# A change to a kernel

A Trainium2 kernel in raw Bass. Each change is traced through the code before it is run; then its result is given, and at the end why.

## The inputs

The reference program's inputs, by name, type and shape:

~~~text
x: float32 [64, 128, 128]
adj: float32 [64, 128, 128]
L0_gnn_w_se: float32 [3, 128]
L0_gnn_b_se: float32 [3]
L0_gnn_conv1_w: float32 [128, 128, 1]
L0_gnn_bn1_g: float32 [128]
L0_gnn_bn1_b: float32 [128]
L0_gnn_bn1_m: float32 [128]
L0_gnn_bn1_v: float32 [128]
L0_gnn_conv2_w: float32 [128, 128, 17]
L0_gnn_bn2_g: float32 [128]
L0_gnn_bn2_b: float32 [128]
L0_gnn_bn2_m: float32 [128]
L0_gnn_bn2_v: float32 [128]
L0_gnn_w_msg: float32 [128, 128]
L0_gnn_b_msg: float32 [128]
L0_gnn_w_ih: float32 [384, 256]
L0_gnn_b_ih: float32 [384]
L0_gnn_w_hh: float32 [384, 128]
L0_gnn_b_hh: float32 [384]
L1_gnn_weight: float32 [128, 128]
L1_gnn_bias: float32 [128]
~~~

## The kernel

This version passes the check below. Lines that stand in the diff are not repeated here, as marked.

~~~python
import concourse.bass as bass
from concourse import mybir
from contextlib import ExitStack
F32 = mybir.dt.float32
F32R = mybir.dt.float32r
ALU = mybir.AluOpType
ACT = mybir.ActivationFunctionType
B, N, D = 64, 128, 128
GG = 4
W = GG * N
NG = B // GG
TAPS = 17
PAD = TAPS // 2
EPS = 1e-5
SE = 9
# ... lines 16 to 22 stand in the diff
        def sb(name, shape, dt=F32):
            return ctx.enter_context(nc.sbuf_tensor(name, shape, dt))
        def pb(name):
            return ctx.enter_context(nc.psum_tensor(name, [128, 512], F32))
        def sem(name):
            return ctx.enter_context(nc.semaphore(name))
        x_all = sb("x_all", [128, B * D])
        adj_all = sb("adj_all", [128, B * N])
        vec = sb("vec", [128, NV])
# ... lines 32 to 41 stand in the diff
        w_msg = early[:, 2 * D:3 * D]
        w_l1 = late[:, 0:D]
        msg_bias = late[:, D:D + W]
        l1_bias = late[:, D + W:D + 2 * W]
        neg_half = sb("neg_half", [128, GG])
        bn_var = sb("bn_var", [128, 2])
        bn_rs = sb("bn_rs", [128, 2])
# ... lines 49 to 54 stand in the diff
        st1 = sb("st1", [128, GG, 6])
        mv1 = sb("mv1", [128, GG, 2])
        ve1 = sb("ve1", [128, GG])
        rs1 = sb("rs1", [128, GG])
        hn = sb("hn", [128, W])
        hT = [sb(f"hT{i}", [128, W]) for i in range(2)]
# ... lines 61 to 69 stand in the diff
        right = sb("right", [SE, W])
        expd = sb("expd", [128, W])
        attT = sb("attT", [128, W])
        msg_t = sb("msg_t", [128, W])
# ... lines 74 to 90 stand in the diff
        st2 = sb("st2", [128, GG, 6])
        mv2 = sb("mv2", [128, GG, 2])
        ve2 = sb("ve2", [128, GG])
        rs2 = sb("rs2", [128, GG])
        hn2 = sb("hn2", [128, W])
        h2 = sb("h2", [128, W])
        uT = sb("uT", [128, W])
# ... lines 98 to 104 stand in the diff
        vec_loaded, early_loaded, conv_loaded, gate_loaded, late_loaded = map(
            sem, ("vec_loaded", "early_loaded", "conv_loaded", "gate_loaded", "late_loaded"))
        stored = sem("stored")
        waits_carried = [sem(f"waits_carried_{e}") for e in ("dve", "pool")]
# ... lines 109 to 128 stand in the diff
        def have(eng, s, n):
            if not isinstance(n, int) or n > 0:
                eng.wait_ge(s, n)
        def carry(eng):
            eng.sem_inc(waits_carried[eng is nc.gpsimd], 1)
        def steps(eng, step, first=-2):
            for t in range(first, 2):
                step(t, t // 2, t % 2)
            with eng.Fori(1, NG // 2 - 1) as u:
                step(2 * u, u, 0)
                step(2 * u + 1, u, 1)
            for t in range(NG - 2, NG + 1):
                step(t, t // 2, t % 2)
        def live(t, k=0):
            return not isinstance(t, int) or 0 <= t + k < NG
        def cols(g):
            return bass.ds(g * W, W)
        def graph(g, j):
            return bass.ds(g * W + j * N, N)
        def loaded(eng, pair, u, par, k):
            eng.wait_ge(pair[(par + k) % 2], 16 * (u + (par + k) // 2 + 1))
        block = ctx.enter_context(nc.Block())
        @block.sync
        def _(sp):
# ... lines 153 to 160 stand in the diff
                loaded(sp, adj_loaded, u, par, 2)
                sp.dma_start(x_all[:, cols(t + 4)], x_in[:, cols(t + 4)]).then_inc(x_loaded[par], 16)
                sp.dma_start(adj_all[:, cols(t + 4)], adj_in[:, cols(t + 4)]).then_inc(adj_loaded[par], 16)
            def step(t, u, par):
                if live(t, 4) and not (isinstance(t, int) and t + 4 < 2):
                    load(t, u, par)
                if live(t, -1):
                    sp.wait_ge(out_set, t)
# ... lines 169 to 174 stand in the diff
            for t in range(NG - 4, NG + 1):
                step(t, t // 2, t % 2)
            sp.wait_ge(stored, 16 * NG)
        @block.tensor
        def _(pe):
            def split_product(acc, w_hi, w_lo, m_hi, m_lo, start, stop):
# ... lines 181 to 191 stand in the diff
                return split_product(acc[:], gate_hi[:, w], gate_lo[:, w], m_hi[:], m_lo[:], start, stop)
# ... lines 193 to 198 stand in the diff
                    have(pe, hn_set, a + 1)
                    have(pe, nlo_set, a)
                    for j in range(GG):
                        last = pe.transpose(pF[:, j * N:(j + 1) * N], hn[:, j * N:(j + 1) * N], ident[:])
# ... lines 203 to 229 stand in the diff
                if live(t, 1):
                    have(pe, sy_set, a + 1)
                    for j in range(GG):
                        last = pe.matmul(pF[:, j * N:(j + 1) * N], hT[other][:, j * N:(j + 1) * N], w_msg,
# ... lines 234 to 240 stand in the diff
                    for j in range(GG):
                        last = pe.matmul(pF[:, j * N:(j + 1) * N], left[:, j * N:(j + 1) * N],
                                         right[:, j * N:(j + 1) * N], start=True, stop=True)
                    last.then_inc(dist_done, 1)
                if live(t):
                    if isinstance(t, int) and t == 0:
                        pe.wait_ge(gate_split, 1)
                    have(pe, v_set, g)
                    have(pe, tz_set, g)
                    gate_part(pN, 2, 2, h_hi[par], h_lo[par], True, True)
                    gate_part(pR, 2, 0, h_hi[par], h_lo[par], True, False)
                    gate_part(pZ, 2, 1, h_hi[par], h_lo[par], True, False)
                    have(pe, nlo_set, g + 1)
                    gate_part(pR, 1, 0, n_hi[par], n_lo[par], False, False)
                    gate_part(pZ, 1, 1, n_hi[par], n_lo[par], False, False)
                    gate_part(pI, 1, 2, n_hi[par], n_lo[par], True, False)
                if live(t, -1):
                    have(pe, h2_set, d + 1)
                    for j in range(GG):
                        last = pe.matmul(pH[:, j * N:(j + 1) * N], h2[:, j * N:(j + 1) * N],
                                         adj_all[:, graph(d, j)], start=True, stop=True)
                    last.then_inc(uT_done, 1)
                if live(t):
                    have(pe, xclo_set, g + 1)
                    gate_part(pR, 0, 0, xc_hi, xc_lo, False, True)
                    gate_part(pZ, 0, 1, xc_hi, xc_lo, False, True)
                    gate_part(pI, 0, 2, xc_hi, xc_lo, False, True).then_inc(gates_done, 1)
                if live(t, 1):
                    have(pe, att_set, a + 1)
                    have(pe, msg_set, a + 1)
                    for j in range(GG):
                        last = pe.matmul(pF[:, j * N:(j + 1) * N], msg[:, j * N:(j + 1) * N],
                                         attT[:, j * N:(j + 1) * N], start=True, stop=True)
                    last.then_inc(nmp_done, 1)
                if live(t, -1):
                    have(pe, uT_set, d + 1)
                    if isinstance(t, int) and t == 1:
                        pe.wait_ge(late_loaded, 16)
                    for j in range(GG):
                        last = pe.matmul(pH[:, j * N:(j + 1) * N], uT[:, j * N:(j + 1) * N], w_l1,
                                         start=True, stop=True)
                    last.then_inc(l1_done, 1)
            steps(pe, step)
        @block.scalar
        def _(act):
            act.dma_start(vec[:], vec_in).then_inc(vec_loaded, 16)
            act.dma_start(adj_all[:, 0:W], adj_in[:, 0:W]).then_inc(adj_loaded[0], 16)
            act.dma_start(adj_all[:, W:2 * W], adj_in[:, W:2 * W]).then_inc(adj_loaded[1], 16)
            act.dma_start(late[:], late_in).then_inc(late_loaded, 16)
            act.wait_ge(vecs_set, 1)
# ... lines 291 to 318 stand in the diff
                    act.activation(h2[:], hn2[:], ACT.Relu).then_inc(h2_set, 1)
                if live(t, 1):
                    have(act, dist_done, a + 1)
                    have(act, att_set, a)
                    act.activation(expd[:], pF[:], ACT.Exp, scale=-1.0).then_inc(exp_set, 1)
                if live(t, -1):
# ... lines 325 to 333 stand in the diff
            dve.memset(neg_half[:], -0.5).then_inc(half_set, 1)
            dve.wait_ge(vec_loaded, 16)
            dve.tensor_scalar(bn_var[:, 0:1], vec[:, V_V1:V_V1 + 1], EPS, None, ALU.add)
            dve.tensor_scalar(bn_var[:, 1:2], vec[:, V_V2:V_V2 + 1], EPS, None, ALU.add).then_inc(var_set, 1)
            dve.tensor_tensor(rz_s[:], vec[:, V_IR:V_IZ + 1], vec[:, V_HR:V_HZ + 1], ALU.add).then_inc(rzs_set, 1)
            dve.wait_ge(bnrs_set, 1)
            dve.tensor_tensor(bn_a[:, 0:1], bn_rs[:, 0:1], vec[:, V_G1:V_G1 + 1], ALU.mult)
            dve.tensor_tensor(bn_a[:, 1:2], bn_rs[:, 1:2], vec[:, V_G2:V_G2 + 1], ALU.mult).then_inc(bna_set, 1)
            dve.wait_ge(bna_set, 1)
            dve.tensor_tensor(bn_t[:, 0:1], bn_a[:, 0:1], vec[:, V_M1:V_M1 + 1], ALU.mult)
            dve.tensor_tensor(bn_t[:, 1:2], bn_a[:, 1:2], vec[:, V_M2:V_M2 + 1], ALU.mult).then_inc(bnt_set, 1)
            dve.wait_ge(bnt_set, 1)
            dve.tensor_tensor(bn_b[:, 0:1], vec[:, V_B1:V_B1 + 1], bn_t[:, 0:1], ALU.subtract)
# ... lines 347 to 360 stand in the diff
                loaded(dve, x_loaded, u, par, 2)
                for j in range(GG):
                    last = dve.bn_stats(st1[:, j, :], x_all[:, graph(b, j)])
                last.then_inc(st1_set, 1)
                have(dve, st1_set, b + 1)
                carry(dve)
                for j in range(GG):
                    last = dve.bn_aggr(mv1[:, j, :], st1[:, j, :])
                last.then_inc(mv1_set, 1)
                have(dve, mv1_set, b + 1)
                dve.tensor_scalar(ve1[:], mv1[:, :, 1], EPS, None, ALU.add).then_inc(ve1_set, 1)
            def apply1(t):
                b = t + 2
                have(dve, rs1_set, b + 1)
                have(dve, hT_placed, b)
                for j in range(GG):
                    last = dve.tensor_scalar(hn[:, j * N:(j + 1) * N], x_all[:, graph(b, j)], mv1[:, j, 0:1],
                                             rs1[:, j:j + 1], ALU.subtract, ALU.mult)
                last.then_inc(hn_set, 1)
# ... lines 380 to 395 stand in the diff
                    apply1(t)
# ... lines 397 to 415 stand in the diff
                    last.then_inc(st2_set, 1)
                    have(dve, st2_set, d + 1)
                    carry(dve)
                    for j in range(GG):
                        last = dve.bn_aggr(mv2[:, j, :], st2[:, j, :])
                    last.then_inc(mv2_set, 1)
                    have(dve, mv2_set, d + 1)
                    dve.tensor_scalar(ve2[:], mv2[:, :, 1], EPS, None, ALU.add).then_inc(ve2_set, 1)
                if live(t, 1):
                    if isinstance(t, int) and t == -1:
                        dve.wait_ge(late_loaded, 16)
                    have(dve, msg_done, a + 1)
                    have(dve, msg_set, a)
                    dve.tensor_tensor(msg_t[:], pF[:], msg_bias, ALU.add).then_inc(msgt_set, 1)
                if live(t, -1):
                    have(dve, rs2_set, d + 1)
                    have(dve, h2_set, d)
                    for j in range(GG):
                        last = dve.tensor_scalar(hn2[:, j * N:(j + 1) * N], x1[:, j * N:(j + 1) * N],
# ... lines 435 to 443 stand in the diff
                    dve.tensor_scalar(xc_hi[:], ct[:], 0.0, None, ALU.max).then_inc(xchi_set, 1)
                    have(dve, xchi_set, g + 1)
                    dve.scalar_tensor_tensor(xc_lo[:], ct[:], 0.0, xc_hi[:].bitcast(F32), ALU.max, ALU.subtract)\
                       .then_inc(xclo_set, 1)
                if live(t, 1):
                    loaded(dve, adj_loaded, u, par, 1)
                    have(dve, exp_set, a + 1)
                    have(dve, nmp_done, a)
                    dve.tensor_tensor(attT[:], expd[:], adj_all[:, cols(a)], ALU.mult).then_inc(att_set, 1)
# ... lines 453 to 467 stand in the diff
            pool.memset(ident[:], 0.0).then_inc(ident_zero, 1)
            pool.wait_ge(ident_zero, 1)
            pool.affine_select(out=ident[:], in_=ident[:], compare_op=ALU.not_equal, fill=1.0, base=0,
                               pattern=[[-1, 128]], channel_multiplier=1).then_inc(ident_set, 1)
            pool.wait_ge(half_set, 1)
            pool.wait_ge(var_set, 1)
# ... lines 474 to 522 stand in the diff
                    pool.tensor_tensor(x1b[:], x1[:], l1_bias, ALU.add).then_inc(x1b_set, 1)
            steps(pool, step)
def kernel(**inputs):
    import numpy as np
    import concourse.bacc as bacc
    from concourse.bass_utils import run_bass_kernel_spmd
    p = {k: np.asarray(v) for k, v in inputs.items()}
    f = {k.removeprefix("L0_gnn_"): v for k, v in p.items()}
    one, zero = np.ones(3, np.float32), np.zeros(3, np.float32)
    gap = np.zeros(SE2 - SE, np.float32)
    tail = np.zeros(128 - SE2 - SE, np.float32)
    b_se, w_se = f["b_se"], f["w_se"].T
    zw = np.zeros((D, 3), np.float32)
    se_x = np.concatenate([b_se, b_se, one, gap, b_se, one, b_se, tail])
    se_t = np.concatenate([one, b_se, one, gap, -2 * one, one, b_se, tail])
    se_a = np.concatenate([zero, one, zero, gap, zero, zero, one, tail])
    w_s = np.concatenate([w_se, w_se, zw, np.zeros((D, SE2 - SE), np.float32), w_se, zw, w_se,
                          np.zeros((D, 128 - SE2 - SE), np.float32)], axis=1)
    vec = np.stack([f["bn1_g"], f["bn1_b"], f["bn1_m"], f["bn1_v"], f["bn2_g"], f["bn2_b"], f["bn2_m"], f["bn2_v"],
                    *f["b_ih"].reshape(3, D), *f["b_hh"].reshape(3, D), se_x, se_t, se_a], axis=1)
    rows = lambda b: np.broadcast_to(np.tile(b, GG), (128, W))
    arrays = {
        "x_in": p["x"].transpose(1, 0, 2).reshape(N, B * D),
# ... lines 546 to 552 stand in the diff
    arrays = {k: np.ascontiguousarray(a) for k, a in arrays.items()}
    nc = bacc.Bacc("TRN2", target_bir_lowering=False, num_devices=1)
    args = [nc.dram_tensor(k, a.shape, F32, kind="ExternalInput").ap() for k, a in arrays.items()]
    out = nc.dram_tensor("out", (N, B * D), F32, kind="ExternalOutput").ap()
    gnn_kernel(nc, *args, out)
    r = run_bass_kernel_spmd(nc, [arrays], core_ids=[0])
    return r.results[0]["out"].reshape(N, B, D).transpose(1, 0, 2)
~~~

## The check

Each version is built for the chip and then run in the instruction-level simulator with its race detector on. The run must end, and the outputs must be finite and agree with the reference within bounds. A version can fail by a data race, a semaphore race, a deadlock, NaN or inf, wrong values, a read of memory that it has not written, or a refusal by the build. The simulator fills memory that was never written with NaN and refuses most reads of bytes that still belong to an earlier tile. The race detector takes semaphore waits and drains, with what follows from them, as order. Queue order serves between TensorE's matmuls and transposes, except in the row-tile case below; on another engine it does not order a compute instruction's write after an earlier compute instruction's read, whatever the distance. It also counts as data races, when nothing orders them, two engines on one PSUM bank and 32-partition quadrant, reads included; two matmuls from different row tiles of one tiling mode into one bank and quadrant; and two Pool instructions in which different Q7 cores both read or both write the same 16 partitions, the cores being counted from each operand's start partition. A wait on an engine's compute instruction covers its earlier compute instructions. Most reads of SBUF or PSUM bytes last written under another tensor's name are refused, padding included.

## Change 1, to the kernel above

~~~diff
--- before.py
+++ after.py
@@ -16,7 +16,11 @@
 SE2 = 32
 V_G1, V_B1, V_M1, V_V1, V_G2, V_B2, V_M2, V_V2, V_IR, V_IZ, V_IN, V_HR, V_HZ, V_HN, V_SX, V_ST, V_SA = range(17)
 NV = 17
-CHUNKS = ((0, 5), (5, 9), (9, 13), (13, 17))
+HALF = N // 2
+TE, TO = (TAPS + 1) // 2, TAPS // 2
+HA = HALF + 2
+PW = HALF + TE + 2
+PE0, PO0 = PAD // 2, PAD // 2 + 1
 def gnn_kernel(nc, x_in, adj_in, vec_in, early_in, conv_in, gate_in, late_in, out):
     ctx = ExitStack()
     with ctx:
@@ -32,10 +36,10 @@
         early = sb("early", [128, 3 * D])
         early_hi = sb("early_hi", [128, 2 * D], F32R)
         early_lo = sb("early_lo", [128, 2 * D], F32R)
-        conv = sb("conv", [128, TAPS * D])
-        conv_hi = sb("conv_hi", [128, TAPS * D], F32R)
-        conv_lo = sb("conv_lo", [128, TAPS * D], F32R)
-        gate = conv[:, 0:9 * D]
+        conv = x_all[:, B * D - (TAPS + TO) * D:]
+        conv_hi = sb("conv_hi", [128, (TAPS + TO) * D], F32R)
+        conv_lo = sb("conv_lo", [128, (TAPS + TO) * D], F32R)
+        gate = x_all[:, B * D - (TAPS + TO + 9) * D:B * D - (TAPS + TO) * D]
         gate_hi = sb("gate_hi", [128, 9 * D], F32R)
         gate_lo = sb("gate_lo", [128, 9 * D], F32R)
         late = sb("late", [128, D + 2 * W])
@@ -49,6 +53,7 @@
         bn_a = sb("bn_a", [128, 2])
         bn_t = sb("bn_t", [128, 2])
         bn_b = sb("bn_b", [128, 2])
+        neg_a2 = sb("neg_a2", [128, 1])
         rz_s = sb("rz_s", [128, 2])
         rz_b = sb("rz_b", [128, 2])
         hn_b = sb("hn_b", [128, 1])
@@ -61,9 +66,9 @@
         hTb = [sb(f"hTb{i}", [128, W]) for i in range(2)]
         h_hi = [sb(f"h_hi{i}", [128, W], F32R) for i in range(2)]
         h_lo = [sb(f"h_lo{i}", [128, W], F32R) for i in range(2)]
-        c1 = sb("c1", [128, GG, N])
-        c1_hi = [sb(f"c1_hi{i}", [128, GG, N + 2 * PAD], F32R) for i in range(2)]
-        c1_lo = [sb(f"c1_lo{i}", [128, GG, N + 2 * PAD], F32R) for i in range(2)]
+        c1 = sb("c1", [128, 3, GG, PW])
+        c1_hi = [sb(f"c1_hi{i}", [128, 3, GG, PW], F32R) for i in range(2)]
+        c1_lo = [sb(f"c1_lo{i}", [128, 3, GG, PW], F32R) for i in range(2)]
         sx = sb("sx", [SE2 + SE, W])
         sy = sb("sy", [SE2 + SE, W])
         left = sb("left", [SE, W])
@@ -74,17 +79,21 @@
         msg = sb("msg", [128, W])
         n_hi = [sb(f"n_hi{i}", [128, W], F32R) for i in range(2)]
         n_lo = [sb(f"n_lo{i}", [128, W], F32R) for i in range(2)]
+        A2 = sb("A2", [128, GG, HA])
+        base_e = sb("base_e", [128, GG, HALF])
+        base_o = sb("base_o", [128, GG, HALF])
+        odd = sb("odd", [128, GG, HALF])
         ct = sb("ct", [128, W])
         xc_hi = sb("xc_hi", [128, W], F32R)
         xc_lo = sb("xc_lo", [128, W], F32R)
         tr = sb("tr", [128, W])
         tz = sb("tz", [128, W])
         ghn = sb("ghn", [128, W])
-        u = sb("u", [128, W])
+        rh = sb("rh", [128, W])
         v = sb("v", [128, W])
         nn = sb("nn", [128, W])
-        dif = sb("dif", [128, W])
-        zw = sb("zw", [128, W])
+        zh = sb("zh", [128, W])
+        zn = sb("zn", [128, W])
         oT = sb("oT", [128, W])
         x1 = sb("x1", [128, W])
         x1b = sb("x1b", [128, W])
@@ -98,7 +107,7 @@
         ident = sb("ident", [128, 128])
         pF = pb("pF")
         pH = pb("pH")
-        pC = pb("pC")
+        pA, pBC = pb("pA"), pb("pBC")
         pR, pZ, pI, pN = pb("pR"), pb("pZ"), pb("pI"), pb("pN")
         x_loaded = [sem(f"x_loaded{i}") for i in range(2)]
         adj_loaded = [sem(f"adj_loaded{i}") for i in range(2)]
@@ -109,20 +118,22 @@
         half_set, var_set, bnrs_set, bna_set, bnt_set, bnb_set, rzs_set, vecs_set = map(
             sem, ("half_set", "var_set", "bnrs_set", "bna_set", "bnt_set", "bnb_set", "rzs_set", "vecs_set"))
         ident_zero, ident_set, pads_set = map(sem, ("ident_zero", "ident_set", "pads_set"))
-        early_rounded, early_split, conv_rounded, conv_split, gate_rounded, gate_split = map(
-            sem, ("early_rounded", "early_split", "conv_rounded", "conv_split", "gate_rounded", "gate_split"))
+        early_rounded, early_split, conv_rounded, conv_split, sum_set, gate_rounded, gate_split = map(
+            sem, ("early_rounded", "early_split", "conv_rounded", "conv_split", "sum_set", "gate_rounded", "gate_split"))
         st1_set, mv1_set, ve1_set, rs1_set, hn_set = map(sem, ("st1_set", "mv1_set", "ve1_set", "rs1_set", "hn_set"))
         hT_placed, hT_set, hhi_set, hlo_set, hTb_set = map(
             sem, ("hT_placed", "hT_set", "hhi_set", "hlo_set", "hTb_set"))
-        conv1_done, c1_set, c1hi_set, c1lo_set = map(sem, ("conv1_done", "c1_set", "c1hi_set", "c1lo_set"))
+        conv1_done, c1_set, c1sum_set, c1hi_set, c1lo_set = map(
+            sem, ("conv1_done", "c1_set", "c1sum_set", "c1hi_set", "c1lo_set"))
         s_done, sy_set, lr_set = map(sem, ("s_done", "sy_set", "lr_set"))
         dist_done, exp_set, att_set = map(sem, ("dist_done", "exp_set", "att_set"))
         msg_done, msgt_set, msg_set = map(sem, ("msg_done", "msgt_set", "msg_set"))
         nmp_done, nhi_set, nlo_set = map(sem, ("nmp_done", "nhi_set", "nlo_set"))
-        conv2_done, ct_set, xchi_set, xclo_set = map(sem, ("conv2_done", "ct_set", "xchi_set", "xclo_set"))
+        convA_done, A2_set, base_set, conv2_done, odd_set, ct_set, xchi_set, xclo_set = map(
+            sem, ("convA_done", "A2_set", "base_set", "conv2_done", "odd_set", "ct_set", "xchi_set", "xclo_set"))
         gates_done = sem("gates_done")
-        ghn_set, tz_set, u_set, v_set, nn_set, dif_set, zw_set, oT_set = map(
-            sem, ("ghn_set", "tz_set", "u_set", "v_set", "nn_set", "dif_set", "zw_set", "oT_set"))
+        ghn_set, tz_set, u_set, v_set, nn_set, zh_set, zn_set, oT_set = map(
+            sem, ("ghn_set", "tz_set", "u_set", "v_set", "nn_set", "zh_set", "zn_set", "oT_set"))
         o_placed, x1_set, st2_set, mv2_set, ve2_set, rs2_set, hn2_set, h2_set, x1b_set = map(
             sem, ("o_placed", "x1_set", "st2_set", "mv2_set", "ve2_set", "rs2_set", "hn2_set", "h2_set", "x1b_set"))
         uT_done, uT_set, l1_done, out_set = map(sem, ("uT_done", "uT_set", "l1_done", "out_set"))
@@ -153,8 +164,7 @@
             sp.dma_start(x_all[:, 0:W], x_in[:, 0:W]).then_inc(x_loaded[0], 16)
             sp.dma_start(early[:], early_in).then_inc(early_loaded, 16)
             sp.dma_start(x_all[:, W:2 * W], x_in[:, W:2 * W]).then_inc(x_loaded[1], 16)
-            sp.dma_start(conv[:], conv_in).then_inc(conv_loaded, 16)
-            sp.wait_ge(conv_split, 1)
+            sp.dma_start(conv[:, 0:TAPS * D], conv_in).then_inc(conv_loaded, 16)
             sp.dma_start(gate, gate_in).then_inc(gate_loaded, 16)
             def load(t, u, par):
                 loaded(sp, x_loaded, u, par, 2)
@@ -169,6 +179,7 @@
                     sp.dma_start(out[:, cols(t - 1)], x_all[:, cols(t - 1)]).then_inc(stored, 16)
             for t in range(-2, 2):
                 step(t, t // 2, t % 2)
+            sp.wait_ge(gate_split, 1)
             with sp.Fori(1, NG // 2 - 2) as u:
                 step(2 * u, u, 0)
                 step(2 * u + 1, u, 1)
@@ -181,11 +192,16 @@
                 pe.matmul(acc, w_hi, m_hi, start=start, stop=False)
                 pe.matmul(acc, w_hi, m_lo, start=False, stop=False)
                 return pe.matmul(acc, w_lo, m_hi, start=False, stop=stop)
-            def conv2_taps(par, lo, hi):
+            def conv2_taps(par, product, lo, hi):
+                taps = TO if product == 1 else TE
+                acc = (pA[:, 0:GG * HA], pBC[:, 0:W // 2], pBC[:, W // 2:W])[product]
+                start, width = ((0, HA), (1, HALF), (1, HALF))[product]
                 for k in range(lo, hi):
-                    last = split_product(pC[:], conv_hi[:, k * D:(k + 1) * D], conv_lo[:, k * D:(k + 1) * D],
-                                         c1_hi[par][:, :, k:k + N], c1_lo[par][:, :, k:k + N],
-                                         start=k == 0, stop=k == TAPS - 1)
+                    w = k if product == 0 or k == TO and product == 2 else (TE + k if product == 1 else TAPS + k)
+                    last = split_product(acc, conv_hi[:, w * D:(w + 1) * D], conv_lo[:, w * D:(w + 1) * D],
+                                         c1_hi[par][:, product, :, start + k:start + k + width],
+                                         c1_lo[par][:, product, :, start + k:start + k + width],
+                                         start=k == 0, stop=k == taps - 1)
                 return last
             def gate_part(acc, part, which, m_hi, m_lo, start, stop):
                 w = slice((3 * part + which) * D, (3 * part + which + 1) * D)
@@ -193,6 +209,12 @@
             def step(t, u, par):
                 a, g, d = t + 1, t, t - 1
                 other = 1 - par
+                if live(t):
+                    if isinstance(t, int) and t == 0:
+                        pe.wait_ge(conv_split, 1)
+                    have(pe, c1lo_set, g + 1)
+                    have(pe, A2_set, g)
+                    conv2_taps(par, 0, 0, TE).then_inc(convA_done, 1)
                 if live(t, 1):
                     if isinstance(t, int) and t == -1:
                         pe.wait_ge(ident_set, 1)
@@ -203,27 +225,28 @@
                     last.then_inc(hT_placed, 1)
                 if live(t):
                     if isinstance(t, int) and t == 0:
-                        pe.wait_ge(conv_split, 1)
-                        pe.wait_ge(pads_set, 1)
-                    have(pe, c1lo_set, g + 1)
+                        pe.wait_ge(conv_split, 2)
                     have(pe, ct_set, g)
-                    conv2_taps(par, *CHUNKS[0])
-                    conv2_taps(par, *CHUNKS[1])
+                    conv2_taps(par, 1, 0, TO)
                 if live(t, 1):
                     if isinstance(t, int) and t == -1:
                         pe.wait_ge(early_split, 1)
                     have(pe, hlo_set, a + 1)
+                    split_product(pF[:], early_hi[:, D:2 * D], early_lo[:, D:2 * D], h_hi[other][:], h_lo[other][:],
+                                  True, True).then_inc(s_done, 1)
                     have(pe, out_set, a - 2)
                     split_product(pH[:], early_hi[:, 0:D], early_lo[:, 0:D], h_hi[other][:], h_lo[other][:],
                                   True, True).then_inc(conv1_done, 1)
-                    split_product(pF[:], early_hi[:, D:2 * D], early_lo[:, D:2 * D], h_hi[other][:], h_lo[other][:],
-                                  True, True).then_inc(s_done, 1)
-                if live(t):
-                    conv2_taps(par, *CHUNKS[2])
+                if live(t):
+                    if isinstance(t, int) and t == 0:
+                        pe.wait_ge(conv_split, 3)
+                    conv2_taps(par, 2, 0, 4)
                 if live(t, -1):
                     have(pe, oT_set, d + 1)
                     if live(t, 1):
                         have(pe, c1_set, a + 1)
+                    else:
+                        have(pe, out_set, d)
                     for j in range(GG):
                         last = pe.transpose(pH[:, j * N:(j + 1) * N], oT[:, j * N:(j + 1) * N], ident[:])
                     last.then_inc(o_placed, 1)
@@ -234,7 +257,7 @@
                                          start=True, stop=True)
                     last.then_inc(msg_done, 1)
                 if live(t):
-                    conv2_taps(par, *CHUNKS[3]).then_inc(conv2_done, 1)
+                    conv2_taps(par, 2, 4, TE).then_inc(conv2_done, 1)
                 if live(t, 1):
                     have(pe, lr_set, a + 1)
                     have(pe, msgt_set, a + 1)
@@ -291,28 +314,33 @@
             def step(t, u, par):
                 a, g, d = t + 1, t, t - 1
                 other = 1 - par
-                if live(t, -1):
-                    have(act, gates_done, d + 1)
-                    act.activation(tr[:], pR[:], ACT.Tanh, bias=rz_b[:, 0:1], scale=0.5)
-                    act.activation(ghn[:], pN[:], ACT.Identity, bias=hn_b[:, 0:1], scale=0.5).then_inc(ghn_set, 1)
-                    have(act, oT_set, d)
-                    act.activation(tz[:], pZ[:], ACT.Tanh, bias=rz_b[:, 1:2], scale=0.5).then_inc(tz_set, 1)
-                    have(act, v_set, d + 1)
-                    act.activation(nn[:], v[:], ACT.Tanh, bias=vec[:, V_IN:V_IN + 1], scale=1.0).then_inc(nn_set, 1)
+                if live(t):
+                    have(act, convA_done, g + 1)
+                    have(act, base_set, g)
+                    act.activation(A2[:].rearrange("p g m -> p (g m)"), pA[:, 0:GG * HA], ACT.Identity, bias=0.0,
+                                   scale=bn_a[:, 1:2]).then_inc(A2_set, 1)
                 if live(t, 1):
                     have(act, hT_placed, a + 1)
-                    have(act, dif_set, a - 1)
+                    have(act, zh_set, a - 1)
                     act.activation(hT[other][:], pF[:], ACT.Relu).then_inc(hT_set, 1)
-                    have(act, conv1_done, a + 1)
-                    have(act, c1lo_set, a)
-                    act.activation(c1[:].rearrange("p g n -> p (g n)"), pH[:], ACT.Relu, bias=bn_b[:, 0:1],
-                                   scale=bn_a[:, 0:1]).then_inc(c1_set, 1)
                     have(act, s_done, a + 1)
                     have(act, lr_set, a)
                     act.activation(sx[:], pF[0:SE2 + SE, :], ACT.Identity, bias=vec[0:SE2 + SE, V_SX:V_SX + 1],
                                    scale=1.0)
                     act.activation(sy[:], pF[0:SE2 + SE, :], ACT.Identity, bias=vec[0:SE2 + SE, V_ST:V_ST + 1],
                                    scale=vec[0:SE2 + SE, V_SA:V_SA + 1]).then_inc(sy_set, 1)
+                    if isinstance(t, int) and t == -1:
+                        act.wait_ge(pads_set, 1)
+                    have(act, conv1_done, a + 1)
+                    have(act, c1lo_set, a)
+                    nodes = pH[:].rearrange("p (g m two) -> p g m two", g=GG, two=2)
+                    act.activation(c1[:, 0, :, PE0:PE0 + HALF], nodes[:, :, :, 0], ACT.Relu, bias=bn_b[:, 0:1],
+                                   scale=bn_a[:, 0:1])
+                    act.activation(c1[:, 1, :, PO0:PO0 + HALF], nodes[:, :, :, 1], ACT.Relu, bias=bn_b[:, 0:1],
+                                   scale=bn_a[:, 0:1]).then_inc(c1_set, 1)
+                    have(act, msgt_set, a + 1)
+                    have(act, nmp_done, a)
+                    act.activation(msg[:], msg_t[:], ACT.Relu).then_inc(msg_set, 1)
                 if live(t, -1):
                     have(act, hn2_set, d + 1)
                     have(act, uT_done, d)
@@ -325,9 +353,18 @@
                     have(act, uT_done, d + 1)
                     have(act, l1_done, d)
                     act.activation(uT[:], pH[:], ACT.Copy).then_inc(uT_set, 1)
+                if live(t):
+                    have(act, gates_done, g + 1)
+                    act.activation(tr[:], pR[:], ACT.Tanh, bias=rz_b[:, 0:1], scale=0.5)
+                    act.activation(ghn[:], pN[:], ACT.Identity, bias=hn_b[:, 0:1], scale=0.5).then_inc(ghn_set, 1)
+                    have(act, oT_set, g)
+                    act.activation(tz[:], pZ[:], ACT.Tanh, bias=rz_b[:, 1:2], scale=0.5).then_inc(tz_set, 1)
                 if live(t, 1):
                     have(act, nmp_done, a + 1)
                     act.activation(n_hi[other][:], pF[:], ACT.Copy).then_inc(nhi_set, 1)
+                if live(t):
+                    have(act, v_set, g + 1)
+                    act.activation(nn[:], v[:], ACT.Tanh, bias=vec[:, V_IN:V_IN + 1], scale=1.0).then_inc(nn_set, 1)
             steps(act, step)
         @block.vector
         def _(dve):
@@ -347,14 +384,12 @@
             dve.tensor_tensor(bn_b[:, 1:2], vec[:, V_B2:V_B2 + 1], bn_t[:, 1:2], ALU.subtract)
             dve.wait_ge(rzs_set, 1)
             dve.tensor_scalar(rz_b[:], rz_s[:], 0.5, None, ALU.mult)
+            dve.tensor_scalar(neg_a2[:], bn_a[:, 1:2], -1.0, None, ALU.mult)
             dve.tensor_scalar(hn_b[:], vec[:, V_HN:V_HN + 1], 0.5, None, ALU.mult).then_inc(vecs_set, 1)
-            for buf in (*c1_hi, *c1_lo):
-                dve.memset(buf[:, :, 0:PAD].bitcast(F32), 0.0)
-                last = dve.memset(buf[:, :, PAD + N:2 * PAD + N].bitcast(F32), 0.0)
-            last.then_inc(pads_set, 1)
-            def split(whole, hi, lo, rounded, done):
+            dve.memset(c1[:], 0.0).then_inc(pads_set, 1)
+            def split(whole, hi, lo, rounded, done, n=1):
                 dve.tensor_copy(hi, whole).then_inc(rounded, 1)
-                dve.wait_ge(rounded, 1)
+                dve.wait_ge(rounded, n)
                 dve.tensor_tensor(lo, whole, hi.bitcast(F32), ALU.subtract).then_inc(done, 1)
             def normalise1(t, u, par):
                 b = t + 2
@@ -380,16 +415,6 @@
             def step(t, u, par):
                 a, g, d = t + 1, t, t - 1
                 other = 1 - par
-                if live(t, -1):
-                    have(dve, ghn_set, d + 1)
-                    dve.scalar_tensor_tensor(u_[:], tr[:], 1.0, ghn[:], ALU.add, ALU.mult).then_inc(u_set, 1)
-                    have(dve, u_set, d + 1)
-                    dve.tensor_tensor(v[:], pI[:], u_[:], ALU.add).then_inc(v_set, 1)
-                    have(dve, dif_set, d + 1)
-                    dve.scalar_tensor_tensor(zw[:], tz[:], 1.0, dif[:], ALU.add, ALU.mult).then_inc(zw_set, 1)
-                    have(dve, zw_set, d + 1)
-                    have(dve, o_placed, d)
-                    dve.scalar_tensor_tensor(oT[:], zw[:], 0.5, nn[:], ALU.mult, ALU.add).then_inc(oT_set, 1)
                 if live(t, 2):
                     normalise1(t, u, par)
                 if isinstance(t, int) and t == -2:
@@ -397,19 +422,32 @@
                     dve.wait_ge(early_loaded, 16)
                     split(early[:, 0:2 * D], early_hi[:], early_lo[:], early_rounded, early_split)
                 if live(t, 1):
+                    have(dve, hT_set, a + 1)
+                    dve.tensor_copy(h_hi[other][:], hT[other][:]).then_inc(hhi_set, 1)
+                    have(dve, hhi_set, a + 1)
+                    dve.tensor_tensor(h_lo[other][:], hT[other][:], h_hi[other][:].bitcast(F32), ALU.subtract)\
+                       .then_inc(hlo_set, 1)
+                if live(t, 2) and not (isinstance(t, int) and t == -2):
+                    apply1(t)
+                if live(t, 1):
                     have(dve, sy_set, a + 1)
                     have(dve, dist_done, a)
                     dve.tensor_tensor(left[:], sx[0:SE, :], sy[0:SE, :], ALU.mult)
                     dve.tensor_tensor(right[:], sx[SE2:SE2 + SE, :], sy[SE2:SE2 + SE, :], ALU.mult).then_inc(lr_set, 1)
-                if live(t, 2) and not (isinstance(t, int) and t == -2):
-                    apply1(t)
                 if isinstance(t, int) and t == -1:
                     dve.wait_ge(conv_loaded, 16)
-                    split(conv[:], conv_hi[:], conv_lo[:], conv_rounded, conv_split)
+                    for n, (lo, hi) in enumerate(((0, TE), (TE, TAPS), (TAPS, TAPS + TO))):
+                        if n == 2:
+                            dve.tensor_tensor(conv[:, lo * D:hi * D], conv[:, 0:TO * D], conv[:, TE * D:TAPS * D],
+                                              ALU.add).then_inc(sum_set, 1)
+                            dve.wait_ge(sum_set, 1)
+                        c = slice(lo * D, hi * D)
+                        split(conv[:, c], conv_hi[:, c], conv_lo[:, c], conv_rounded, conv_split, n + 1)
                 if live(t, -1):
                     have(dve, o_placed, d + 1)
                     have(dve, x1b_set, d)
-                    dve.tensor_tensor(x1[:], pH[:], x_all[:, cols(d)], ALU.add).then_inc(x1_set, 1)
+                    dve.scalar_tensor_tensor(x1[:], pH[:], 0.5, x_all[:, cols(d)], ALU.mult, ALU.add)\
+                       .then_inc(x1_set, 1)
                     have(dve, x1_set, d + 1)
                     for j in range(GG):
                         last = dve.bn_stats(st2[:, j, :], x1[:, j * N:(j + 1) * N])
@@ -435,9 +473,16 @@
                                                  mv2[:, j, 0:1], rs2[:, j:j + 1], ALU.subtract, ALU.mult)
                     last.then_inc(hn2_set, 1)
                 if live(t):
+                    phase = ct[:].rearrange("p (g m two) -> p g m two", g=GG, two=2)
+                    pB = pBC[:, 0:W // 2].rearrange("p (g m) -> p g m", g=GG)
+                    pC = pBC[:, W // 2:W].rearrange("p (g m) -> p g m", g=GG)
                     have(dve, conv2_done, g + 1)
-                    have(dve, hTb_set, g + 1)
-                    dve.scalar_tensor_tensor(ct[:], pC[:], bn_a[:, 1:2], hTb[par][:], ALU.mult, ALU.add)\
+                    have(dve, base_set, g + 1)
+                    dve.scalar_tensor_tensor(odd[:], pC, bn_a[:, 1:2], base_o[:], ALU.mult, ALU.add)\
+                       .then_inc(odd_set, 1)
+                    dve.scalar_tensor_tensor(phase[:, :, :, 0], pB, bn_a[:, 1:2], base_e[:], ALU.mult, ALU.add)
+                    have(dve, odd_set, g + 1)
+                    dve.scalar_tensor_tensor(phase[:, :, :, 1], pB, neg_a2[:], odd[:], ALU.mult, ALU.add)\
                        .then_inc(ct_set, 1)
                     have(dve, ct_set, g + 1)
                     have(dve, gates_done, g)
@@ -453,15 +498,27 @@
                 if isinstance(t, int) and t == -1:
                     dve.wait_ge(gate_loaded, 16)
                     split(gate, gate_hi[:], gate_lo[:], gate_rounded, gate_split)
+                if live(t):
+                    have(dve, ghn_set, g + 1)
+                    dve.scalar_tensor_tensor(rh[:], tr[:], 1.0, ghn[:], ALU.add, ALU.mult).then_inc(u_set, 1)
+                    have(dve, u_set, g + 1)
+                    dve.tensor_tensor(v[:], pI[:], rh[:], ALU.add).then_inc(v_set, 1)
+                    have(dve, tz_set, g + 1)
+                    dve.scalar_tensor_tensor(zh[:], tz[:], 1.0, hT[par][:], ALU.add, ALU.mult).then_inc(zh_set, 1)
                 if live(t, 1):
                     have(dve, nhi_set, a + 1)
                     dve.tensor_tensor(n_lo[other][:], pF[:], n_hi[other][:].bitcast(F32), ALU.subtract)\
                        .then_inc(nlo_set, 1)
+                if live(t):
+                    have(dve, nn_set, g + 1)
+                    dve.scalar_tensor_tensor(zn[:], tz[:], 1.0, nn[:], ALU.subtract, ALU.mult).then_inc(zn_set, 1)
+                    have(dve, zn_set, g + 1)
+                    have(dve, o_placed, g)
+                    dve.tensor_tensor(oT[:], zh[:], zn[:], ALU.subtract).then_inc(oT_set, 1)
                 if live(t, -1):
                     have(dve, l1_done, d + 1)
                     have(dve, x1b_set, d + 1)
                     dve.tensor_tensor(x_all[:, cols(d)], pH[:], x1b[:], ALU.add).then_inc(out_set, 1)
-            u_ = u
             steps(dve, step)
         @block.gpsimd
         def _(pool):
@@ -474,49 +531,40 @@
             pool.tensor_tensor(bn_rs[:], bn_var[:], neg_half[:, 0:2], ALU.pow).then_inc(bnrs_set, 1)
             pool.wait_ge(vecs_set, 1)
             def step(t, u, par):
-                a, d = t + 1, t - 1
+                a, g, d = t + 1, t, t - 1
                 other = 1 - par
-                if live(t, -1):
-                    have(pool, nn_set, d + 1)
-                    have(pool, zw_set, d)
-                    pool.tensor_tensor(dif[:], hT[other][:], nn[:], ALU.subtract).then_inc(dif_set, 1)
                 if live(t, 2) and isinstance(t, int) and t == -2:
                     have(pool, ve1_set, t + 3)
                     pool.tensor_tensor(rs1[:], ve1[:], neg_half[:], ALU.pow).then_inc(rs1_set, 1)
-                if live(t, 1):
-                    have(pool, hT_set, a + 1)
-                    carry(pool)
-                    pool.tensor_scalar(h_hi[other][:], hT[other][:], 1.0, 0.0, ALU.mult, ALU.add).then_inc(hhi_set, 1)
-                    have(pool, hhi_set, a + 1)
-                    pool.tensor_tensor(h_lo[other][:], hT[other][:], h_hi[other][:].bitcast(F32), ALU.subtract)\
-                        .then_inc(hlo_set, 1)
+                if live(t):
+                    have(pool, A2_set, g + 1)
+                    have(pool, ct_set, g)
+                    phase = hTb[par][:].rearrange("p (g m two) -> p g m two", g=GG, two=2)
+                    pool.tensor_tensor(base_e[:], phase[:, :, :, 0], A2[:, :, 0:HALF], ALU.add)
+                    pool.tensor_tensor(base_o[:], phase[:, :, :, 1], A2[:, :, 1:HALF + 1], ALU.subtract)\
+                        .then_inc(base_set, 1)
                 if live(t, 2) and not (isinstance(t, int) and t == -2):
                     have(pool, ve1_set, t + 3)
                     have(pool, hn_set, t + 2)
                     pool.tensor_tensor(rs1[:], ve1[:], neg_half[:], ALU.pow).then_inc(rs1_set, 1)
                 if live(t, 1):
-                    have(pool, c1_set, a + 1)
-                    have(pool, conv2_done, a - 1)
-                    carry(pool)
-                    pool.tensor_scalar(c1_hi[other][:, :, PAD:PAD + N], c1[:], 1.0, 0.0, ALU.mult, ALU.add)\
-                        .then_inc(c1hi_set, 1)
-                    have(pool, c1hi_set, a + 1)
-                    pool.tensor_tensor(c1_lo[other][:, :, PAD:PAD + N], c1[:],
-                                       c1_hi[other][:, :, PAD:PAD + N].bitcast(F32), ALU.subtract)\
-                        .then_inc(c1lo_set, 1)
-                    have(pool, ct_set, a - 1)
+                    have(pool, hT_set, a + 1)
                     carry(pool)
                     pool.tensor_scalar(hTb[other][:], hT[other][:], bn_b[:, 1:2], 1.0, ALU.add, ALU.mult)\
                         .then_inc(hTb_set, 1)
+                    have(pool, c1_set, a + 1)
+                    pool.tensor_tensor(c1[:, 2, :, PE0:PO0 + HALF], c1[:, 0, :, PE0:PO0 + HALF],
+                                       c1[:, 1, :, PE0:PO0 + HALF], ALU.add).then_inc(c1sum_set, 1)
+                    have(pool, conv2_done, a - 1)
+                    have(pool, c1sum_set, a + 1)
+                    carry(pool)
+                    pool.tensor_scalar(c1_hi[other][:], c1[:], 1.0, 0.0, ALU.mult, ALU.add).then_inc(c1hi_set, 1)
+                    have(pool, c1hi_set, a + 1)
+                    pool.tensor_tensor(c1_lo[other][:], c1[:], c1_hi[other][:].bitcast(F32), ALU.subtract)\
+                        .then_inc(c1lo_set, 1)
                 if live(t, -1):
                     have(pool, ve2_set, d + 1)
                     pool.tensor_tensor(rs2[:], ve2[:], neg_half[:], ALU.pow).then_inc(rs2_set, 1)
-                if live(t, 1):
-                    have(pool, msgt_set, a + 1)
-                    have(pool, nmp_done, a)
-                    carry(pool)
-                    pool.tensor_scalar(msg[:], msg_t[:], 0.0, 0.0, ALU.max, ALU.add).then_inc(msg_set, 1)
-                if live(t, -1):
                     if isinstance(t, int) and t == 1:
                         pool.wait_ge(late_loaded, 16)
                     have(pool, out_set, d)
@@ -546,7 +594,8 @@
         "adj_in": p["adj"].transpose(2, 0, 1).reshape(N, B * N),
         "vec_in": vec,
         "early_in": np.concatenate([f["conv1_w"][:, :, 0].T, w_s, f["w_msg"].T], axis=1),
-        "conv_in": f["conv2_w"].transpose(1, 2, 0).reshape(D, TAPS * D),
+        "conv_in": np.concatenate([f["conv2_w"][:, :, 0::2], f["conv2_w"][:, :, 1::2]], axis=2)
+        .transpose(1, 2, 0).reshape(D, TAPS * D),
         "gate_in": np.concatenate([f["w_ih"][:, 0:D].T, f["w_ih"][:, D:2 * D].T, f["w_hh"].T], axis=1),
         "late_in": np.concatenate([p["L1_gnn_weight"], rows(f["b_msg"]), rows(p["L1_gnn_bias"])], axis=1),
     }
~~~

### Trace

1. Hunks in order.
- Constants: CHUNKS goes; HALF=64, TE=9, TO=8, HA=66, PW=75, PE0=4, PO0=5.
- `conv` and `gate` become views of the tail of `x_all`; conv_hi/lo grow to 25 blocks.
- `neg_a2`, A2, base_e, base_o, odd, rh, zh, zn added; c1 and c1_hi/lo become [128,3,4,75].
- Banks: pC replaced by pA and pBC.
- Semaphores: sum_set, c1sum_set, convA_done, A2_set, base_set, odd_set, zh_set, zn_set.
- SP: conv and gate loads not separated by a wait; `gate_split` wait before the Fori.
- PE: three products A, B, C; s product before conv1; an `out_set` branch for the last step.
- ACT: A2, split c1 writes, msg moved here, gate activations at g.
- DVE: h split moved here, recombination, gate arithmetic at g, x1 scaled by 0.5.
- Pool: base, c1 sum and split.
- Host: taps reordered even then odd.

2. Space, per partition. x_all is 64*128*4=32 KiB; adj_all is 32 KiB. conv_hi and conv_lo are 12.5 KiB each; gate pair 9 KiB; c1 is 900*4=3600 B, four split buffers 14400 B; late 4.5 KiB, early 1.5, early pair 2. That is about 124 KiB. The 2 KiB buffers: hn, hT×2, hTb×2, h_hi/lo×4, sx, sy, left, right, expd, attT, msg_t, msg, n×4, ct, xc×2, tr, tz, ghn, rh, v, nn, zh, zn, oT, x1, x1b, hn2, h2, uT are about 38, so 76 KiB; A2 and the three halves add about 4 KiB, ident 0.5. The sum is near 205 KiB against roughly 208 usable, so bytes are needed.

3. Bytes: x_all 32768, adj_all 32768, early 1536, early pair 2048, conv pair 25600, gate pair 9216, late 4608, c1 family 18000, ident 512: 127056. 2 KiB list counted: hn1, hT2→3, hTb→5, h_hi/lo→9, sx10, sy11, left12, right13, expd14, attT15, msg_t16, msg17, n→21, ct22, xc→24, tr25, tz26, ghn27, rh28, v29, nn30, zh31, zn32, oT33, x1 34, x1b35, hn2 36, h2 37, uT38: 77824. A2 1056, halves 768... base_e is 4*64*4=1024, three give 3072. Small ones: vec 68, st1/st2 192, the rest under 300. Total 209568 or so, against about 208 KiB. The old version held conv 8704 separately with 17408 of pairs and 4352-wide c1 parts, so it was near the same size. It fits by about 3 KiB.

4. Is the aliased tail safe? conv starts at block 64-25=39, gate at 30 and ends at 39, in units of D; a group is 4 blocks, so gate starts inside group 7. Loads before the SP wait: steps t=-2..1 load group t+4, so 2..5 (t=-2,-1 give 2,3; the `t+4<2` guard excludes nothing). Group 5 ends at block 24. The Fori starts at u=1, t=2, group 6. The wait `sp.wait_ge(gate_split, 1)` precedes it. gate_split follows the conv splits on DVE, and a wait on an engine's compute instruction covers its earlier compute instructions, so all tail reads finish. PE reads conv_hi, not the view. The view is under x_all's own name, so no name clash.

5. Deadlock from that wait? DVE splits gate at t=-1, late in the step. It needs dist, exp, nmp of a=0 beforehand; none needs group 6. SP step t=1 waits `out_set` for t=1, i.e. `live(1,-1)`: `sp.wait_ge(out_set, 1)`, reached in DVE step 1, after step -1. Closes.

6. Convolution algebra. Even nodes at c1[:,0] offset 4, odd at c1[:,1] offset 5. y[2m]=sum_k w[k]x[2m+k-8]: even taps w0[i], x_e[m+i-4]; odd taps w1[i], x_o[m+i-4]. y[2m+1]: w0 with x_o[m+i-4], w1 with x_e[m+i-3]. Product A: start 0, width 66, column j reads index j+i, x_e[j+i-4], so A[j]=(w0*x_e)[j], full for j=0..65. Product B: start 1, o index 1+j+i gives x_o[j+i-4]: (w1*x_o)[j], right. y_e=A+B uses A[0:64]. Product C over sum with start 1, weights w0+w1, index 1+j+i: sum[q]=x_e[q-4]+x_o[q-5], so C[j]=Σ(w0+w1)(x_e[j+i-3]+x_o[j+i-4]). It expands to A[j+1]+(w0*x_o)[j]+(w1*x_e)[j+1 shift]+B[j]. y_o=C−A[j+1]−B, matching `A2[:, :, 1:HALF + 1]` subtracted and neg_a2. Tap 8 in C has no w1: weight index 8 with k==TO, right. Weights: B uses TE+k (9..16), C uses 17+k (17..24). Right.

7. Bounds: A's largest index 8+65=73; C's 1+8+63=72; B's 1+7+63=71; PW is 75. The sum write spans 4..68: c1[0,68] is zero and c1[1,4] is zero, from the memset of c1, ordered to ACT by pads_set and to Pool through c1_set. Whole-buffer splits copy zero pads, so c1_hi/lo are fully written. A's width is 4*66=264 columns, inside one bank. All psum tensors: pF,pH,pA,pBC,pR,pZ,pI,pN: eight banks.

8. B and C share bank pBC. B finishes (start at k=0, stop at k=7) before C starts. C's first_mm clears bits over the whole bank and quadrants, not the data, per the Trainium skill's PSUM page; B is complete, so its data stays. C then overwrites and accumulates on its own columns. C's second chunk (4..9) has start false; no start lies between in pBC. Does B of the next graph restart before C is read? `have(pe, ct_set, g)` precedes B; ct_set follows odd, which reads C. Closes. fp32r products with the moving operand [128,4,66]: even counts, and [4,64]. Starts at odd element offsets such as 1+k are element-aligned; the old code used k:k+N as well with odd k.

9. A: `have(pe, A2_set, g)` protects pA. c1lo_set g+1 covers all splits. c1_hi[par] rewritten at a=g+2: `conv2_done, a-1`= g+2 products counted... a-1=g+1 done means group g finished. Good. c1 rewrite by ACT waits `c1lo_set, a`, after Pool's split reads. The pads_set wait is at t=-1 only. c1sum write over c1[2] against the previous c1_lo read by Pool: same engine WAR; Pool waits c1_set a+1, whose ACT waited c1lo_set a. Covered. c1_lo waits c1hi_set.

10. Pool core partitions: all start at 0, so the cores agree. base writes wait A2_set g+1 and `ct_set, g`, which covers odd and even reads of base. hTb[par] read: written earlier by Pool, hTb_set not waited for in step t before base. It was written at step t-1 and followed by c1hi with `have(pool, c1sum_set, a + 1)`; c1sum is later on Pool, and a wait on an engine's compute instruction covers its earlier compute instructions. hTb rewritten after base of two graphs ago read it: Pool WAR on the same engine; later waits on c1sum cover it. A2 rewritten by ACT waits base_set g. Fine.

11. ACT order. PE's pH: conv1 at a → c1 reads; `out_set, a-2` before conv1 covers group a-3. At step t, the previous step's last pH user is l1 of d-1=a-3, read at out_set a-2. Good. In transposes of oT, c1_set a+1, or out_set d for the last. hT write to pF: hT_placed; s product then overwrites pF after hlo_set, so after hT read. msg product waits sy_set. h transposes into pF wait `nlo_set, a`, which reads pF last, and n_hi before. hT[other] overwritten with `zh_set, a-1`: zh of group a-2 read. hTb and h split reads of a-2 are covered by earlier chains: ACT waited c1lo_set for older groups and hlo→s_done. PE's msg matmul reading hT: msgt_set through msg_set. fine.

12. Deadlock order within step t. ACT: A2(g) needs convA, needs c1lo g+1 from the prior Pool step. Pool's base needs ct_set g, DVE step t-1. ACT msg(a) waits msgt_set a+1 from DVE; DVE reaches msgt after x1 and bn2 of d. x1 needs o_placed d+1, PE needing oT_set d+1 (DVE step t-1) and c1_set a+1, issued before msg on ACT. mv2 path needs no ACT. PE before msg needs `sy_set` and C chunk. Good. DVE hn2 waits rs2_set d+1 from Pool, after c1lo a+1 there, which waits `conv2_done, a-1`, g, from the prior step. Fine. ACT h2 waits hn2; DVE ct waits conv2_done g+1: PE emits after msg. DVE xc waits gates_done g. PE dist needs lr_set; exp on ACT follows h2. PE: dist, then gates N/R/Z with v_set g, tz_set g, nlo g+1 prior, uT matmul h2, xclo g+1 from DVE after ct, gates_done. ACT order exp, uT copy, gates. DVE att waits exp. PE nmp waits att and msg. DVE: gates part at t waits ghn after att; ACT ghn waits gates_done and does not need later DVE. tz waits `oT_set, g`, prior step. n_hi waits nmp_done, PE after att. nn waits v_set. DVE n_lo waits nhi. l1 needs uT_set. out waits x1b. No cycle.

13. Gate values. zh=(1+tz)h, zn=(tz−1)n; zh−zn=(1+tz)h+(1−tz)n=2(z h+(1−z)n). The 0.5 in x1 restores it. pN is overwritten only after `v_set, g` and `tz_set, g`: v waits ghn, so pN, pR, pI, pZ are all read. tr and ghn rewrites at g+1 wait gates_done g+1, which chains from v_set g, after rh read. tz waits oT_set g, so zn read. nn's WAR: v_set g+1 follows DVE's oT wait zn_set? v at g+1 follows `zn_set` wait of g in DVE order. v rewritten: ACT nn read of g is behind nn_set. rh by u_set: v read rh earlier on DVE, later waits on ghn chain through gates_done from v_set. zh/zn WAR against oT: oT_set of g is waited for by tz, which gates zh; zn follows nn and tz_set. Closes.

14. DVE WAR on shared engine: odd of g+1 against ct's read of odd at g: DVE waits `ct_set, g + 1` afterwards. ct rewritten: xc_hi, xc_lo reads; PE's gates after xclo, ghn wait covers: DVE waited ghn_set, chain gates_done from xclo_set. Good. oT rewritten with o_placed g. h_hi[other] rewrite at a against gate reads at a-2: hT_set a+1 chains from ACT's zh_set a-1, behind gates_done g. h_lo same. msg write: nmp_done a; msg_t: DVE waits msg_set a. n_hi[other] at a: gates of a-2 read it; nmp_done a+1 comes later on PE, ordered. sx/sy wait lr_set; left wait dist_done a.

15. ACT c1 second hazard: c1 odd-phase reads of pH at stride 2 are legal reads. neg_a2 reads bn_a: bna_set was waited for. Its readers are DVE: neg_a2 is written before `vecs_set`, and DVE itself must see it ordered; hTb (Pool waited vecs_set) → base_set → DVE ordered. The conv sum reads conv after loaded, waits sum_set. Split waits count 1,2,3 on conv_rounded and match. PE waits conv_split 1,2,3.

16. Weighing: the tightest new accesses are the C start in B's bank, closed because B is finished, and the tail alias of `x_all`, closed by `sp.wait_ge(gate_split, 1)`. Space is the remaining doubt with about 3 KiB to spare. Nothing found fails, so the forecast is a pass.

Verdict before the run: it passes the check (chance of passing: 77 in 100).

### Result

The version passed the check.

## Why change 1 passed

A near version failed with a data race:

~~~text
RaceCondition: Single-core race (core 0)
WRITE(x_all) without proper synchronization with prior op READ(x_all) which is DVE instruction #51, but this WRITE is only synchronized with DVE instructions through #50. The current op is SDMA packets on HWDGE queue of SP (qSPDynamicHW) engines 0,1,2,3,4,5,6,7,8,9,10,11,12,13,14,15 (#4 on engine 0).
Prior Instruction I-1468 : DVE TensorTensor out=[dt.float32@x_all_set+7168:[[8192, 128], [1, 1024]]] in=[dt.float32@x_all_set+4992:[[8192, 128], [1, 1024]], dt.float32@x_all_set+6144:[[8192, 128], [1, 1024]]] op=AluOpType.add  update:S[sum_set]++1
[cut]
~~~

From that version to this one:

~~~diff
--- before.py
+++ after.py
@@ -40,5 +40,5 @@
         conv_hi = sb("conv_hi", [128, (TAPS + TO) * D], F32R)
         conv_lo = sb("conv_lo", [128, (TAPS + TO) * D], F32R)
-        gate = conv[:, 0:9 * D]
+        gate = x_all[:, B * D - (TAPS + TO + 9) * D:B * D - (TAPS + TO) * D]
         gate_hi = sb("gate_hi", [128, 9 * D], F32R)
         gate_lo = sb("gate_lo", [128, 9 * D], F32R)
@@ -166,5 +166,4 @@
             sp.dma_start(x_all[:, W:2 * W], x_in[:, W:2 * W]).then_inc(x_loaded[1], 16)
             sp.dma_start(conv[:, 0:TAPS * D], conv_in).then_inc(conv_loaded, 16)
-            sp.wait_ge(conv_split, 2)
             sp.dma_start(gate, gate_in).then_inc(gate_loaded, 16)
             def load(t, u, par):
@@ -247,4 +246,6 @@
                     if live(t, 1):
                         have(pe, c1_set, a + 1)
+                    else:
+                        have(pe, out_set, d)
                     for j in range(GG):
                         last = pe.transpose(pH[:, j * N:(j + 1) * N], oT[:, j * N:(j + 1) * N], ident[:])
~~~

The riskiest place is the weight staging inside `x_all`. `conv` covers columns 4992 to 8191. DVE adds the first eight even taps, columns 4992 to 6015, to the odd taps from 6144 and writes the sum at 7168.

In the near version `gate = conv[:, 0:9 * D]` put the gate load on columns 4992 to 6143. `sp.wait_ge(conv_split, 2)` covered two splits, but the add comes after both. The message names that pair: the SP queue's write of `x_all` against DVE #51, the add with `update:S[sum_set]`, ordered only through #50. The rule is the checker's: a wait covers an engine's instructions only up to the one waited for.

Here `gate` occupies columns 3840 to 4991. It ends where `conv` begins, so its load touches nothing that the add or the conv splits use, and needs no wait. The later x loads that reuse both regions stand behind `sp.wait_ge(gate_split, 1)`. The gate split follows every conv split on DVE. Before that wait SP loads no group above 5, so nothing past column 3071.

The near version also lacked `have(pe, out_set, d)`. At t = 15 and 16 no `c1_set` wait orders the transpose into `pH` after DVE's output read. A race there is likely but not run, since the run stopped earlier.

On a chip. No chip run of this version is shown, and a pass in the simulator leaves that open.

The trace in hindsight. The forecast was right. Steps 4 and 11 decided it. Step 4's block numbers show gate and conv disjoint, though it tested only the later x loads and never asked about the gate load against the conv sum.

- Step 3, "4352-wide c1 parts": each old part held 4 * 144 * 4 = 2304 B. "near the same size" fails too: the parts that step 3 lists, `A2` and the three halves included, grew by 10352 B.
- Step 5, "It needs dist, exp, nmp of a=0 beforehand": at t = -1 the wait is `have(dve, nmp_done, a)` with a = 0, which is skipped.
- Step 9, "g+2 products counted": with a = g+2 the count is g+1, as the same step then says.
- Step 11, "out_set d for the last": the branch serves two steps, t = 15 and t = 16. Step 1's "for the last step" makes the same slip.

The pass settles the space doubt.

To carry over. When a staging buffer becomes a view of another tensor, list the column range and the last reader of each view, late derived sums included. Check that every DMA into an overlapping range waits for that last reader, not for an earlier split.
